# A change to a kernel

A Trainium2 kernel in raw Bass. Each change is traced through the code before it is run; then its result is given, and at the end why.

## The inputs

From the reference program:

~~~python
kernel_name = 'mk_xattn_ffn_d1_seqx_r8_0faba2'
~~~

The reference program's inputs, by name, type and shape:

~~~text
x: float32 [128, 64, 128]
ctx_1024: float32 [128, 64, 128]
L0_ffn_gate_w: float32 [8, 128]
L0_ffn_beta: float32 [8]
L0_ffn_gate_proj_w: float32 [8, 128, 256]
L0_ffn_up_proj_w: float32 [8, 128, 256]
L0_ffn_down_proj_w: float32 [8, 256, 128]
L0_ffn_shared_gate_w: float32 [1, 128, 256]
L0_ffn_shared_up_w: float32 [1, 128, 256]
L0_ffn_shared_down_w: float32 [1, 256, 128]
~~~

## The kernel

This version passes the check below.

~~~python
from contextlib import ExitStack
import concourse.bass as bass
from concourse import mybir
F32 = mybir.dt.float32
F32R = mybir.dt.float32r
BF16 = mybir.dt.bfloat16
U32 = mybir.dt.uint32
I32 = mybir.dt.int32
ALU = mybir.AluOpType
ACT = mybir.ActivationFunctionType
AX_X = mybir.AxisListType.X
P = 128
EPS = 1e-5
MASKED = -1e30
class Step:
    def __init__(self, engine, waits, issue, signal, by, ns, after, number):
        self.engine, self.issue, self.completion, self.by = engine, issue, signal, by
        self.waits = [t for t in waits if t is not None]
        self.ns, self.after, self.number = ns, after, number
class Program:
    LATENCY = 150
    DMA_LATENCY = 2200
    def __init__(self, nc, ctx):
        self.nc, self.ctx = nc, ctx
        self.steps = []
        self.order = {"pe": [], "act": [], "dve": [], "pool": [], "sp": []}
        self.sems, self.counts = {}, {}
        self.at_end = []
    def do(self, engine, waits, issue, signal, by=1, ns=100, after=None, late=0):
        if signal not in self.sems:
            self.sems[signal] = self.ctx.enter_context(self.nc.semaphore("s_" + signal))
            self.counts[signal] = 0
        self.counts[signal] += by
        self.steps.append(Step(engine, waits, issue, (signal, self.counts[signal]), by, ns, after,
                               len(self.steps) + late))
        return signal, self.counts[signal]
    def load(self, engine, waits, out, in_, signal):
        return self.do(engine, waits, lambda e: e.dma_start(out, in_), signal, 16, 60)
    def arrange(self):
        free = {name: 0 for name in self.order}
        known = {}
        waiting = {name: [] for name in self.order}
        for s in self.steps:
            waiting[s.engine].append(s)
        left = len(self.steps)
        while left:
            best = None
            for name, steps in waiting.items():
                seen = set()
                for s in steps[:160]:
                    if s.completion[0] in seen:
                        continue
                    seen.add(s.completion[0])
                    if any(t not in known for t in s.waits):
                        continue
                    start = max([free[name]] + [known[t] for t in s.waits])
                    if best is None or (start, s.number) < best[:2]:
                        best = (start, s.number, s)
            start, _, s = best
            free[s.engine] = start + s.ns
            known[s.completion] = start + s.ns + (self.DMA_LATENCY if s.by == 16 else self.LATENCY)
            waiting[s.engine].remove(s)
            self.order[s.engine].append(s)
            left -= 1
    def run(self, name, e):
        waited = {}
        for s in self.order[name]:
            for sem, count in s.waits:
                if waited.get(sem, 0) < count:
                    waited[sem] = count
                    e.wait_ge(self.sems[sem], count)
            s.issue(e).then_inc(self.sems[s.completion[0]], s.by)
            if s.after is not None:
                s.after(e)
        for sem, count in (t for engine, t in self.at_end if engine == name):
            e.wait_ge(self.sems[sem], count)
def build(nc, x, ctx_in, gate_w, beta, gate_proj, up_proj, down_proj, shared_gate, shared_up,
          shared_down, out, sorted_rows):
    B, T, D = x.shape
    E, _, M = gate_proj.shape
    N = B * T
    MC = M // P
    K = 2
    GT = 4
    GN = GT * P
    NB = GN // T
    G = N // GN
    SCALE = float(D) ** -0.5
    ROW = D + 1 + K
    LIST = N + P
    CHOICE = E * LIST + P
    TILES = (N + E * (P - 1)) // P
    NO_TOKEN = 1 << 24
    WN = 2 * (2 * M + MC * D)
    assert T == 64 and D == P and M == 2 * P
    x_rows = x.rearrange("b s d -> (b s) d").rearrange("(g t p) d -> g p t d", g=G, t=GT)
    out_flat = out.rearrange("b s d -> (b s) d")
    out_rows = out_flat.rearrange("(g t p) d -> g p t d", g=G, t=GT)
    ctx_rows = ctx_in.rearrange("b s d -> (b s) d").rearrange("(g t p) d -> g p t d", g=G, t=GT)
    with ExitStack() as ctx:
        prog = Program(nc, ctx)
        do, load = prog.do, prog.load
        def sb(name, shape, dt=F32):
            return ctx.enter_context(nc.sbuf_tensor(name, shape, dt))
        def bank(name):
            return ctx.enter_context(nc.psum_tensor(name, [P, 512], F32))
        ident = sb("ident", [P, P])
        ident_bf = sb("ident_bf", [P, P], BF16)
        ones_bf = sb("ones_bf", [P, P], BF16)
        before_bf = sb("before_bf", [P, P], BF16)
        last_row = sb("last_row", [P, P])
        mask = sb("mask", [P, GT, T], BF16)
        minus_half = sb("minus_half", [P, 2, GT])
        expert_number = sb("expert_number", [P, E])
        list_start = sb("list_start", [P, K, E])
        tile_number = sb("tile_number", [P, 1])
        choice_start = sb("choice_start", [P, K])
        ones_e = sb("ones_e", [P, E])
        padding = sb("padding", [P, ROW])
        beta_all = sb("beta_all", [P, E])
        WARM = 40
        warm = sb("warm", [P, 512], BF16)
        staged = sb("staged", [P, 3, 2 * M + MC * D])
        W = sb("W", [P, (E + 1) * WN], F32R)
        GU_HI, GU_LO, DN_HI, DN_LO = 0, 2 * M, 4 * M, 4 * M + MC * D
        router = sb("router", [E, D])
        router_T = sb("router_T", [D, E])
        router_hi = sb("router_hi", [D, E], F32R)
        router_lo = sb("router_lo", [D, E], F32R)
        x_sb = sb("x_sb", [P, 4, GT, D])
        c_sb = sb("c_sb", [P, 4, GT, D])
        stats = sb("stats", [P, 2, GT, 6])
        moments = sb("moments", [P, 2, 2, GT, 2])
        var_eps = sb("var_eps", [P, 2, 2, GT])
        rstd = sb("rstd", [P, 2, 2, GT])
        shift = sb("shift", [P, 2, 2, GT])
        xn = sb("xn", [P, GT, D])
        xn_T = sb("xn_T", [D, GN])
        ctx_T = sb("ctx_T", [D, NB, T])
        neg_max = sb("neg_max", [P, GT])
        exp_bias = sb("exp_bias", [P, GT])
        probs = sb("probs", [P, GT, T])
        row_sum = sb("row_sum", [P, GT])
        inv_sum = sb("inv_sum", [P, GT])
        probs_T = sb("probs_T", [P, GT, P])
        x2 = sb("x2", [P, 4, GT, D])
        rows = sb("rows", [P, 4, GT, ROW])
        xn2_hi = sb("xn2_hi", [D, 4, GN], F32R)
        xn2_lo = sb("xn2_lo", [D, 4, GN], F32R)
        biased = sb("biased", [P, GT, E])
        top8 = sb("top8", [P, GT, 8])
        top_index = sb("top_index", [P, GT, 8], U32)
        tanh_l = sb("tanh_l", [P, GT, E])
        tanh_c = sb("tanh_c", [P, GT, K])
        chosen = sb("chosen", [P, GT, K, E], BF16)
        list_next = sb("list_next", [P, K, E])
        picked = sb("picked", [P, GT, K, E])
        rank = sb("rank", [P, GT, K, E])
        slot_f = sb("slot_f", [P, GT, K])
        slot = sb("slot", [P, 4, GT, K], I32)
        th = sb("th", [P, MC, GN])
        gated = sb("gated", [P, MC, GN])
        hid = sb("hid", [P, MC, GN])
        hid_hi = sb("hid_hi", [P, MC, GN], F32R)
        hid_lo = sb("hid_lo", [P, MC, GN], F32R)
        y_T = sb("y_T", [D, GN])
        acc = sb("acc", [P, 2, GT, D])
        count = sb("count", [P, K, E])
        count_i = sb("count_i", [P, K, E], I32)
        tiles_i = sb("tiles_i", [P, K, E], I32)
        tiles_f = sb("tiles_f", [P, K, E])
        until = sb("until", [P, K, E])
        past = sb("past", [P, K, E])
        past_tiles = sb("past_tiles", [P, K, E])
        expert = sb("expert", [P, K])
        tiles_before = sb("tiles_before", [P, K])
        table = sb("table", [P, 2, K])
        table_row = sb("table_row", [1, 2 * K, P], I32)
        list_end = sb("list_end", [1, K, E], I32)
        NR = 16
        AHEAD = 6
        tile_in = sb("tile_in", [P, NR, ROW])
        tx_hi = sb("tx_hi", [D, 2, 2, P], F32R)
        tx_lo = sb("tx_lo", [D, 2, 2, P], F32R)
        t_silu = sb("t_silu", [P, 2, M])
        t_hid = sb("t_hid", [P, 2, 2, M])
        th_hi = sb("th_hi", [P, 2, 2 * M], F32R)
        th_lo = sb("th_lo", [P, 2, 2 * M], F32R)
        t_out = sb("t_out", [P, NR, D])
        gu_pair = [ctx.enter_context(nc.psum_tensor(f"gu_pair{i}", [P, 2, 512], F32)) for i in range(2)]
        banks = [gu_pair[i // 2][:, i % 2] for i in range(4)] + [bank(f"bank{i}")[:, :] for i in range(4, 8)]
        steps = [
            lambda e: e.memset(ident[:], 0.0),
            lambda e: e.affine_select(out=ident[:], in_=ident[:], compare_op=ALU.not_equal, fill=1.0,
                                      base=0, pattern=[[-1, P]], channel_multiplier=1),
            lambda e: e.tensor_copy(ident_bf[:], ident[:]),
            lambda e: e.memset(ones_bf[:], 1.0),
            lambda e: e.affine_select(out=before_bf[:], in_=ones_bf[:], compare_op=ALU.is_gt, fill=0.0,
                                      base=0, pattern=[[1, P]], channel_multiplier=-1),
            lambda e: e.memset(mask[:], 0.0)]
        for half in range(2):
            part = mask[half * T:(half + 1) * T]
            steps.append(lambda e, part=part: e.affine_select(
                out=part, in_=part, compare_op=ALU.is_ge, fill=MASKED, base=0,
                pattern=[[0, GT], [-1, T]], channel_multiplier=1))
        imprecise = dict(allow_small_or_imprecise_dtypes=True)
        steps += [
            lambda e: e.memset(minus_half[:], -0.5),
            lambda e: e.iota(expert_number[:], pattern=[[1, E]], base=0, channel_multiplier=0, **imprecise),
            lambda e: e.iota(list_start[:], pattern=[[0, K], [LIST, E]], base=0, channel_multiplier=0, **imprecise),
            lambda e: e.iota(tile_number[:], pattern=[[0, 1]], base=0, channel_multiplier=1, **imprecise),
            lambda e: e.memset(ones_e[:], 1.0),
            lambda e: e.memset(choice_start[:, 0:1], 0.0),
            lambda e: e.memset(choice_start[:, 1:2], float(CHOICE)),
            lambda e: e.memset(padding[:], 0.0),
            lambda e: e.memset(padding[:, D:D + 1].bitcast(I32), NO_TOKEN),
            lambda e: e.memset(last_row[:], 0.0),
            lambda e: e.affine_select(out=last_row[:], in_=last_row[:], compare_op=ALU.not_equal, fill=1.0,
                                      base=1 - P, pattern=[[0, P]], channel_multiplier=1)]
        constants = None
        for step in steps:
            constants = do("pool", [constants], step, "const")
        shifted = do("dve", [constants], lambda e: e.tensor_scalar(
            list_start[:, 1], list_start[:, 1], float(CHOICE), None, ALU.add), "list_start")
        shifted = do("dve", [shifted], lambda e: e.tensor_copy(list_next[:, :, :], list_start[:, :, :]), "list_start")
        done = {}
        def at(name, g):
            return done[name, g] if g >= 0 or (name, g) in done else None
        def load_group(g):
            done["x_in", g] = load("sp", [at("x2", g - 4)], x_sb[:, g % 4], x_rows[g], f"x_in{g % 4}")
            done["c_in", g] = load("sp", [at("attended", g - 4)], c_sb[:, g % 4], ctx_rows[g], f"c_in{g % 4}")
        t = do("dve", [], lambda e: e.memset(warm[:], 0.0), "warm")
        zeroed = do("dve", [], lambda e: e.memset(probs_T[:, :, :], 0.0), "zeroed")
        def wm(e):
            for _ in range(WARM):
                r = e.matmul(banks[7], warm[:, 0:P], warm[:], start=True, stop=True)
            return r
        warm_up = do("pe", [t], wm, "warm_up", ns=WARM * 213)
        load_group(0)
        router_in = load("sp", [], router[:], gate_w, "router_in")
        beta_in = load("sp", [], beta_all[:], beta.rearrange("(a e) -> a e", a=1).broadcast_to([P, E]), "beta_in")
        load_group(1)
        for k in range(K):
            padded = load("act", [constants], sorted_rows[k * CHOICE + E * LIST:(k + 1) * CHOICE, :],
                          padding[:], "padding_out")
        sources = [(gate_proj[i], up_proj[i], down_proj[i]) for i in range(E)] + [
            (shared_gate[0], shared_up[0], shared_down[0])]
        def load_weights(j, ex):
            b = j % 3
            free = [done.get(("w_lo", j - 3))]
            load("sp", free, staged[:, b, 0:M], sources[ex][0], f"w_in{b}")
            load("sp", free, staged[:, b, M:2 * M], sources[ex][1], f"w_in{b}")
            done["w_in", j] = load("sp", free, staged[:, b, 2 * M:].rearrange("p (c h) -> p c h", c=MC),
                                   sources[ex][2].rearrange("(c p) h -> p c h", c=MC), f"w_in{b}")
        def split_weights(j, ex):
            b, w = j % 3, ex * WN
            pieces = [(0, 2 * M, w + GU_HI, w + GU_LO), (2 * M, 2 * M + MC * D, w + DN_HI, w + DN_LO)]
            def hi(e):
                for a, z, h, _ in pieces:
                    r = e.activation(W[:, h:h + z - a], staged[:, b, a:z], ACT.Copy)
                return r
            h = do("act", [done["w_in", j]], hi, "w_hi", ns=900)
            def lo(e):
                for a, z, h, l in pieces:
                    r = e.tensor_tensor(W[:, l:l + z - a], staged[:, b, a:z],
                                        W[:, h:h + z - a].bitcast(F32), ALU.subtract)
                return r
            done["w_lo", j] = do("dve" if ex == E else "pool", [h], lo, f"w_lo{int(ex == E)}")
        r = do("pe", [router_in, constants],
               lambda e: e.transpose(banks[3][:, 0:E], router[:], ident[0:E, 0:E]), "router_T")
        r = do("dve", [r], lambda e: e.tensor_copy(router_T[:], banks[3][:, 0:E]), "router_T_copy")
        r = do("dve", [r], lambda e: e.tensor_copy(router_hi[:], router_T[:]), "router_hi")
        router_done = do("dve", [r], lambda e: e.tensor_tensor(
            router_lo[:], router_T[:], router_hi[:].bitcast(F32), ALU.subtract), "router_lo")
        LEAD = 2
        def moments_of(g, n, slot, src, waits):
            def st(e):
                for i in range(GT):
                    r = e.bn_stats(stats[:, n, i], src[:, i])
                return r
            a = do("dve", waits + [at(f"moments{n}", g - 1)], st, f"stats{n}", ns=820)
            def ag(e):
                for i in range(GT):
                    r = e.bn_aggr(moments[:, slot, n, i], stats[:, n, i])
                return r
            done[f"moments{n}", g] = do("dve", [a, at("shift", slot_user(slot, g, n))], ag, f"moments{n}", ns=310)
        def slot_user(slot, g, n):
            return (g - LEAD if n == 0 else g) - 2
        def norm_scales(r):
            n0 = 0 if r + LEAD < G else 1
            n1 = 2 if r >= 0 else 1
            s, h = r % 2, slice(n0, n1)
            waits = []
            if n0 == 0:
                waits.append(done["moments0", r + LEAD])
            if n1 == 2:
                waits.append(done["moments1", r])
            free = [at("normal0", r + LEAD - 2), at("normal1", r - 2)]
            c = do("dve", waits + [at("rstd", r - 2)], lambda e: e.tensor_scalar(
                var_eps[:, s, h], moments[:, s, h, :, 1], EPS, None, ALU.add), f"var_eps", ns=72)
            done["rstd", r] = c = do("pool", [c] + free, lambda e: e.tensor_tensor(
                rstd[:, s, h], var_eps[:, s, h], minus_half[:, h], ALU.pow), f"rstd", ns=960)
            done["shift", r] = do("dve", [c] + free, lambda e: e.scalar_tensor_tensor(
                out=shift[:, s, h], in0=moments[:, s, h, :, 0], scalar=-1.0, in1=rstd[:, s, h],
                op0=ALU.mult, op1=ALU.mult), f"shift", ns=72)
        def normalise(g, n, dst, src, waits):
            r = g - (LEAD if n == 0 else 0)
            def nm(e):
                for i in range(GT):
                    v = e.activation(dst[:, i], src[:, i], ACT.Identity, bias=shift[:, r % 2, n, i:i + 1],
                                     scale=rstd[:, r % 2, n, i:i + 1])
                return v
            done[f"normal{n}", g] = do("act", [done["shift", r]] + waits, nm, f"normal{n}", ns=1170)
        def query_moments(g):
            moments_of(g, 0, (g - LEAD) % 2, x_sb[:, g % 4], [done["x_in", g]])
        def group_steps(g):
            A, C, O, X, CT = banks[0:5]
            b4, b2 = g % 4, g % 2
            normalise(g, 0, xn, x_sb[:, b4], [at("xn_transposed", g - 1)])
            def tc(e):
                for i in range(GT):
                    r = e.transpose(CT[:, i * P:(i + 1) * P], c_sb[:, b4, i], ident[:])
                return r
            t = do("pe", [done["c_in", g], constants, at("ctx_T", g - 1)], tc, "ctx_transposed", ns=430)
            done["ctx_T", g] = do("act", [t, at("scores", g - 1)], lambda e: e.activation(
                ctx_T[:, :, :], CT[:, :].rearrange("p (b s) -> p b s", b=NB), ACT.Copy), "ctx_T", ns=520)
            def tx(e):
                for i in range(GT):
                    r = e.transpose(A[:, i * P:(i + 1) * P], xn[:, i], ident[:])
                return r
            t = done["xn_transposed", g] = do("pe", [done["normal0", g], at("exp", g - 1)], tx, "xn_transposed", ns=430)
            done["xn_T", g] = do("act", [t, at("scores", g - 1)],
                                 lambda e: e.activation(xn_T[:], A[:], ACT.Copy), "xn_T", ns=520)
            def sc(e):
                e.matmul(A[:, 0:GT * T], ident_bf[:], mask[:, :, :].rearrange("p t k -> p (t k)"),
                         start=True, stop=False, skip_group_check=True)
                for i in range(GT):
                    for half in range(2):
                        q = xn_T[:, i * P + half * T:i * P + (half + 1) * T]
                        r = e.matmul(A[half * T:(half + 1) * T, i * T:(i + 1) * T], q, ctx_T[:, 2 * i + half],
                                     start=False, stop=True, skip_group_check=True)
                return r
            done["scores", g] = do("pe", [done["xn_T", g], done["ctx_T", g]], sc, "scores", ns=1440)
            S = A[:, 0:GT * T].rearrange("p (t k) -> p t k", t=GT)
            mx = do("dve", [done["scores", g], at("exp_bias", g - 1)],
                    lambda e: e.tensor_reduce(neg_max[:], S, AX_X, ALU.max, negate=True), "row_max", ns=340)
            done["exp_bias", g] = do("dve", [mx, at("exp", g - 1)], lambda e: e.tensor_scalar(
                exp_bias[:], neg_max[:], SCALE, None, ALU.mult), "exp_bias", ns=72)
            def ex(e):
                for i in range(GT):
                    r = e.activation(probs[:, i], S[:, i], ACT.Exp, bias=exp_bias[:, i:i + 1], scale=SCALE,
                                     accum_out=row_sum[:, i:i + 1])
                return r
            done["exp", g] = do("act", [done["exp_bias", g], at("probs_transposed", g - 1), at("inv_sum", g - 1)],
                                ex, "exp", ns=1250)
            done["inv_sum", g] = do("dve", [done["exp", g], at("x2", g - 1)],
                                    lambda e: e.reciprocal(inv_sum[:], row_sum[:]), "inv_sum", ns=95)
            def tp(e):
                for i in range(GT):
                    for half in range(2):
                        h = slice(half * T, (half + 1) * T)
                        r = e.matmul(C[h, i * T:(i + 1) * T], probs[:, i], ident[:, h], start=True, stop=True, skip_group_check=True)
                return r
            t = done["probs_transposed", g] = do("pe", [done["exp", g], at("probs_T", g - 1)], tp, "probs_transposed", ns=430)
            def pc(e):
                for half in range(2):
                    h = slice(half * T, (half + 1) * T)
                    r = e.activation(probs_T[h, :, h], C[h, 0:GT * T].rearrange("p (t k) -> p t k", t=GT), ACT.Copy)
                return r
            done["probs_T", g] = do("act", [t, zeroed, at("attended", g - 1)], pc, "probs_T", ns=620)
            def pv(e):
                for i in range(GT):
                    r = e.matmul(O[:, i * D:(i + 1) * D], probs_T[:, i], c_sb[:, b4, i], start=True, stop=True)
                return r
            done["attended", g] = do("pe", [done["probs_T", g], at("x2", g - 1)], pv, "attended", ns=1280)
            def rs(e):
                for i in range(GT):
                    r = e.scalar_tensor_tensor(out=x2[:, b4, i], in0=O[:, i * D:(i + 1) * D],
                                               scalar=inv_sum[:, i:i + 1], in1=x_sb[:, b4, i],
                                               op0=ALU.mult, op1=ALU.add)
                return r
            done["x2", g] = do("dve", [done["attended", g], done["inv_sum", g], at("summed", g - 4)], rs, "x2", ns=1040)
            moments_of(g, 1, b2, x2[:, b4], [done["x2", g]])
            if g + LEAD < G:
                query_moments(g + LEAD)
            norm_scales(g)
            sent = at("scattered", g - 4)
            normalise(g, 1, rows[:, b4, :, 0:D], x2[:, b4], [sent, constants])
            done["token_number", g] = do("pool", [sent, constants], lambda e: e.iota(
                rows[:, b4, :, D:D + 1].bitcast(I32), pattern=[[P, GT], [0, 1]], base=g * GN,
                channel_multiplier=1), "token_number", ns=94)
            def tx2(e):
                for i in range(GT):
                    r = e.transpose(X[:, i * P:(i + 1) * P], rows[:, b4, i, 0:D], ident[:])
                return r
            t = do("pe", [done["normal1", g], router_done, at("rank", g - 1), at("list_next", g - 1)], tx2, "xn2_transposed", ns=430)
            hi = do("act", [t, at("up1", g - 4), at("xn2_lo", g - 4)],
                    lambda e: e.activation(xn2_hi[:, b4], X[:], ACT.Copy), "xn2_hi", ns=520)
            done["xn2_lo", g] = do("dve", [hi, at("up1", g - 4)], lambda e: e.tensor_tensor(
                xn2_lo[:, b4], X[:], xn2_hi[:, b4].bitcast(F32), ALU.subtract), "xn2_lo", ns=610)
            def lg(e):
                for i in range(GT):
                    s = slice(i * P, (i + 1) * P)
                    parts = ((xn2_hi, router_hi), (xn2_hi, router_lo), (xn2_lo, router_hi))
                    for j, (a, b) in enumerate(parts):
                        r = e.matmul(X[:, i * E:(i + 1) * E], a[:, b4, s], b[:], start=(j == 0), stop=(j == 2))
                return r
            t = do("pe", [done["xn2_lo", g]], lg, "logits_mm", ns=650)
            L = X[:, 0:GT * E].rearrange("p (t e) -> p t e", t=GT)
            a = do("dve", [t, beta_in, at("top_index", g - 1)], lambda e: e.tensor_tensor(
                biased[:, :, :], L,
                beta_all[:, :].rearrange("p (a e) -> p a e", a=1).broadcast_to([P, GT, E]), ALU.add), "biased", ns=102)
            th_l = done["tanh_logits", g] = do("act", [t, a, at("picked", g - 1)], lambda e: e.activation(
                tanh_l[:, :, :], L, ACT.Tanh, scale=0.5), "tanh_logits", ns=200)
            def mx8(e):
                for i in range(GT):
                    r = e.max(top8[:, i], biased[:, i])
                return r
            b = do("dve", [a], mx8, "top8", ns=310)
            def mi(e):
                for i in range(GT):
                    r = e.max_index(top_index[:, i], top8[:, i], biased[:, i])
                return r
            b = done["top_index", g] = do("dve", [b, at("one_hot", g - 1)], mi, "top_index", ns=310)
            hot = done["one_hot", g] = do("dve", [b, constants, at("rank_mm", g - 1), at("list_next", g - 1),
                                                  at("slot", g - 1)], lambda e: e.tensor_tensor(
                chosen[:, :, :, :],
                expert_number[:, :].rearrange("p (a c e) -> p a c e", a=1, c=1).broadcast_to([P, GT, K, E]),
                top_index[:, :, 0:K].rearrange("p t (k a) -> p t k a", a=1).broadcast_to([P, GT, K, E]),
                ALU.is_equal), "one_hot", ns=140)
            def rk(e):
                KE = K * E
                R = X[:, 64:64 + GT * KE]
                flat = chosen[:, :, :, :].rearrange("p t k e -> p t (k e)")
                e.matmul(R, before_bf[:], flat.rearrange("p t n -> p (t n)"), start=True, stop=False,
                         skip_group_check=True)
                for j in range(GT - 1):
                    e.matmul(R[:, (j + 1) * KE:].rearrange("p (t n) -> p t n", n=KE), ones_bf[:],
                             flat[:, j:j + 1].broadcast_to([P, GT - 1 - j, KE]), start=False, stop=False,
                             skip_group_check=True)
                return e.matmul(R.rearrange("p (t n) -> p t n", n=KE), last_row[:],
                                list_next[:, :, :].rearrange("p (a k) e -> p a (k e)", a=1).broadcast_to([P, GT, KE]),
                                start=False, stop=True, skip_group_check=True)
            done["rank_mm", g] = do("pe", [hot, at("list_next", g - 1), a, th_l, shifted], rk, "rank_mm", ns=450)
            p = done["picked", g] = do("dve", [hot, th_l, at("weights", g - 1)], lambda e: e.tensor_tensor(
                picked[:, :, :, :], chosen[:, :, :, :],
                tanh_l[:, :, :].rearrange("p t (a e) -> p t a e", a=1).broadcast_to([P, GT, K, E]), ALU.mult),
                "picked", ns=135)
            p = do("dve", [p, at("weights", g - 1)], lambda e: e.tensor_reduce(
                tanh_c[:, :, :], picked[:, :, :, :], AX_X, ALU.add), "tanh_chosen", ns=135)
            done["weights", g] = do("dve", [p, sent], lambda e: e.tensor_scalar(
                rows[:, b4, :, D + 1:D + 1 + K], tanh_c[:, :, :], 0.5, 0.5, ALU.mult, ALU.add), "weights", ns=72)
            R = X[:, 64:64 + GT * K * E].rearrange("p (t k e) -> p t k e", t=GT, k=K)
            t = done["rank", g] = do("dve", [done["rank_mm", g], at("slot", g - 1)], lambda e: e.tensor_tensor(
                rank[:, :, :, :], chosen[:, :, :, :], R, ALU.mult), "rank", ns=190)
            done["list_next", g] = do("dve", [done["rank_mm", g]], lambda e: e.tensor_tensor(
                list_next[:, :, :], chosen[:, GT - 1], R[:, GT - 1], ALU.add), "list_next", ns=140)
            t = do("dve", [t, at("slot", g - 1)], lambda e: e.tensor_reduce(
                slot_f[:, :, :], rank[:, :, :, :], AX_X, ALU.add), "slot_f", ns=135)
            done["slot", g] = do("dve", [t, sent], lambda e: e.tensor_copy(slot[:, b4], slot_f[:, :, :]), "slot", ns=75)
            waits = [done["slot", g], done["weights", g], done["normal1", g], done["token_number", g]]
            for i in range(GT):
                for k in range(K):
                    done["scattered", g] = do("pool", waits, lambda e, i=i, k=k: e.indirect_dma_start(
                        sorted_rows, bass.IndirectOffsetOnAxis(ap=slot[:, b4, i, k:k + 1], axis=0),
                        rows[:, b4, i, :], None), f"scattered{b4}", 16, 1040, late=400)
        def shared_steps(g):
            G0, U0, G1 = banks[5:8]
            b4, b2 = g % 4, g % 2
            for m in range(MC):
                gate, up = ((G0, U0), (G1, G0))[m]
                for k, dst, what in ((0, gate, "gate"), (1, up, "up")):
                    def mm(e, m=m, k=k, dst=dst):
                        c = E * WN + k * M + m * P
                        w = [W[:, c + GU_HI:c + GU_HI + P], W[:, c + GU_LO:c + GU_LO + P]]
                        parts = ((w[0], xn2_hi), (w[0], xn2_lo), (w[1], xn2_hi))
                        for j, (lhs, rhs) in enumerate(parts):
                            r = e.matmul(dst[:], lhs, rhs[:, b4], start=(j == 0), stop=(j == 2))
                        return r
                    free = {"gate0": at("hid1", g - 1), "up0": at("summed", g - 1),
                            "gate1": done["gated1", g - 1] if g else warm_up, "up1": done.get(("gated0", g))}[f"{what}{m}"]
                    done[f"{what}{m}", g] = do("pe", [done["xn2_lo", g], done["w_lo", 0], free], mm, f"{what}{m}", ns=650)
                t2 = done[f"tanh{m}", g] = do("act", [done[f"gate{m}", g], at(f"gated{m}", g - 1)], lambda e, m=m, gate=gate:
                    e.activation(th[:, m], gate[:], ACT.Tanh, scale=0.5), f"tanh{m}", ns=480)
                t2 = done[f"gated{m}", g] = do("dve", [t2, at(f"hid{m}", g - 1)], lambda e, m=m, gate=gate:
                    e.scalar_tensor_tensor(out=gated[:, m], in0=th[:, m], scalar=1.0, in1=gate[:],
                                           op0=ALU.add, op1=ALU.mult), f"gated{m}", ns=610)
            for m in range(MC):
                up = (U0, G0)[m]
                t2 = done[f"hid{m}", g] = do("dve", [done[f"gated{m}", g], done[f"up{m}", g], at(f"hid_lo{m}", g - 1)], lambda e, m=m, up=up:
                    e.tensor_tensor(hid[:, m], gated[:, m], up[:], ALU.mult), f"hid{m}", ns=610)
                t2 = do("act", [t2, at("down", g - 1)],
                        lambda e, m=m: e.activation(hid_hi[:, m], hid[:, m], ACT.Copy), f"hid_hi{m}", ns=560)
                done[f"hid_lo{m}", g] = do("dve", [t2, at("down", g - 1)], lambda e, m=m: e.tensor_tensor(
                    hid_lo[:, m], hid[:, m], hid_hi[:, m].bitcast(F32), ALU.subtract), f"hid_lo{m}", ns=610)
            def dn(e):
                j = 0
                for m in range(MC):
                    c = E * WN + m * D
                    w = [W[:, c + DN_HI:c + DN_HI + D], W[:, c + DN_LO:c + DN_LO + D]]
                    for lhs, rhs in ((w[0], hid_hi), (w[1], hid_hi), (w[0], hid_lo)):
                        r = e.matmul(U0[:], lhs, rhs[:, m], start=(j == 0), stop=(j == 5))
                        j += 1
                return r
            t = done["down", g] = do("pe", [done["hid_lo0", g], done["hid_lo1", g]], dn, "down", ns=1300)
            t = done["y_T", g] = do("act", [t, at("turned", g - 1)],
                                    lambda e: e.activation(y_T[:], U0[:], ACT.Copy, scale=0.5), "y_T", ns=520)
            def tu(e):
                for t in range(GT):
                    r = e.transpose(U0[:, t * P:(t + 1) * P], y_T[:, t * P:(t + 1) * P], ident[:])
                return r
            done["turned", g] = do("pe", [t], tu, "turned", ns=430)
            done["summed", g] = do("dve", [done["turned", g], at("stored", g - 2)], lambda e:
                e.tensor_tensor(acc[:, b2].rearrange("p t d -> p (t d)"), U0,
                                x2[:, b4].rearrange("p t d -> p (t d)"), ALU.add),
                "summed", ns=610)
            done["stored", g] = load("sp", [done["summed", g]], out_rows[g], acc[:, b2], f"stored{b2}")
        load_weights(0, E)
        split_weights(0, E)
        order = [E] + list(range(E))
        for g in range(LEAD):
            query_moments(g)
            norm_scales(g - LEAD)
        BEHIND = 3
        for g in range(G):
            if 2 <= g + 2 < G:
                load_group(g + 2)
            if 1 <= g <= E:
                load_weights(g, order[g])
                split_weights(g, order[g])
            if g >= BEHIND:
                shared_steps(g - BEHIND)
            group_steps(g)
        for g in range(G - BEHIND, G):
            shared_steps(g)
        last = G - 1
        X = banks[3]
        t = do("pe", [done["list_next", last], done["rank", last], done["slot", last]], lambda e: e.matmul(
            X[:, 0:K * E], last_row[:], list_next[:, :, :].rearrange("p k e -> p (k e)"), start=True, stop=True), "ends")
        ends_mm = X[:, 0:K * E].rearrange("p (k e) -> p k e", k=K)
        ends = do("dve", [t], lambda e: e.tensor_copy(list_end[:, :, :], ends_mm[0:1]), "table")
        t0 = do("dve", [t], lambda e: e.tensor_tensor(count[:, :, :], ends_mm, list_start[:, :, :], ALU.subtract), "table")
        t = do("dve", [t0], lambda e: e.tensor_scalar(count_i[:, :, :], count[:, :, :], float(P - 1), None, ALU.add), "table")
        t = do("dve", [t], lambda e: e.tensor_scalar(tiles_i[:, :, :], count_i[:, :, :], 7, None,
                                                     ALU.arith_shift_right), "table")
        t = do("dve", [t], lambda e: e.tensor_copy(tiles_f[:, :, :], tiles_i[:, :, :]), "table")
        for k in range(K):
            t = do("dve", [t], lambda e, k=k: e.tensor_tensor_scan(
                until[:, k], ones_e[:], tiles_f[:, k], 0.0, ALU.mult, ALU.add), "table")
        t = do("dve", [t], lambda e: e.tensor_scalar(past[:, :, :], until[:, :, :], tile_number[:, 0:1], None,
                                                     ALU.is_le), "table")
        u = do("dve", [t], lambda e: e.tensor_reduce(expert[:], past[:, :, :], AX_X, ALU.add), "table")
        t = do("dve", [t], lambda e: e.tensor_tensor(past_tiles[:, :, :], past[:, :, :], tiles_f[:, :, :], ALU.mult), "table")
        t = do("dve", [t], lambda e: e.tensor_reduce(tiles_before[:], past_tiles[:, :, :], AX_X, ALU.add), "table")
        t = do("dve", [t], lambda e: e.tensor_scalar(tiles_before[:], tiles_before[:], tile_number[:, 0:1], -float(P),
                                                     ALU.subtract, ALU.mult), "table")
        t = do("dve", [t, u], lambda e: e.scalar_tensor_tensor(
            out=table[:, 0], in0=expert[:], scalar=float(LIST), in1=tiles_before[:], op0=ALU.mult, op1=ALU.add), "table")
        t = do("dve", [t], lambda e: e.scalar_tensor_tensor(
            out=table[:, 0], in0=table[:, 0], scalar=float(E * LIST), in1=choice_start[:], op0=ALU.min, op1=ALU.add), "table")
        t = do("dve", [t], lambda e: e.tensor_scalar(table[:, 1], expert[:], float(E - 1), float(WN),
                                                     ALU.min, ALU.mult), "table")
        def tr(e):
            for i in range(2 * K):
                r = e.matmul(X[0:1, i * P:(i + 1) * P], table[:, i // K, i % K:i % K + 1], ident[:],
                             start=True, stop=True)
            return r
        t = do("pe", [t, t0, ends], tr, "table_T")
        table_done = do("dve", [t], lambda e: e.tensor_copy(
            table_row[:, :, :].rearrange("p n j -> p (n j)"), X[0:1, 0:2 * K * P]), "table")
        for k in range(K):
            for ex in range(E):
                def pad(e, k=k, ex=ex):
                    v = e.value_load(list_end[0:1, k, ex:ex + 1], min_val=0, max_val=K * CHOICE - P)
                    return e.dma_start(sorted_rows[bass.ds(v, P), :], padding[:])
                padded = do(("sp", "act")[ex % 2], [ends, constants], pad, f"padded{ex % 2}", 16)
                done["padded", ex % 2] = padded
        sorted_done = [done["scattered", g] for g in range(G - 4, G)] + [
            done["padded", 0], done["padded", 1], (("padding_out"), 32)]
        out_written = [done["stored", G - 1], done["stored", G - 2]]
        pairs = K * TILES // 2
        assert K * TILES % 2 == 0
        tok = {}
        def t_at(name, i):
            return tok[name, i] if i >= 0 else None
        def t_load(j):
            k, n = divmod(j, TILES)
            def ld(e):
                v = e.value_load(table_row[0:1, k, n:n + 1], min_val=0, max_val=K * CHOICE - P)
                return e.dma_start(tile_in[:, j % NR], sorted_rows[bass.ds(v, P), :])
            tok["t_in", j] = do("sp", [table_done] + sorted_done + [t_at("t_added", j - NR)], ld, f"t_in{j % NR}", 16, 1060)
        def t_transpose(i):
            def tr(e):
                for h in range(2):
                    r = e.transpose(banks[4][:, h * P:(h + 1) * P], tile_in[:, (2 * i + h) % NR, 0:D], ident[:])
                return r
            first = [done["ctx_T", last]] if i == 0 else []
            t = do("pe", [tok["t_in", 2 * i], tok["t_in", 2 * i + 1], t_at("tx_lo", i - 1)] + first, tr, "t_transposed", ns=215)
            src = banks[4][:, 0:2 * P].rearrange("p (h n) -> p h n", h=2)
            hi = do("act", [t, t_at("t_gate_up", i - 2), t_at("tx_lo", i - 2)],
                    lambda e: e.activation(tx_hi[:, i % 2], src, ACT.Copy), "tx_hi", ns=265)
            tok["tx_lo", i] = do("dve", [hi, t_at("t_gate_up", i - 2)], lambda e: e.tensor_tensor(
                tx_lo[:, i % 2], src, tx_hi[:, i % 2].bitcast(F32), ALU.subtract), "tx_lo", ns=340)
        offsets = {}
        def t_offsets(i):
            def ld(e):
                for h in range(2):
                    k, n = divmod(2 * i + h, TILES)
                    offsets[2 * i + h] = e.value_load(table_row[0:1, K + k, n:n + 1], min_val=0,
                                                      max_val=(E - 1) * WN)
            return ld
        def t_gate_up(i):
            gu = banks[0:2] if i % 2 else banks[2:4]
            earlier = {0: [done["w_lo", E], done["x2", last]], 1: [done["exp", last], done["probs_T", last]]}
            def mm(e):
                if i == 0:
                    t_offsets(0)(e)
                for h in range(2):
                    v = offsets[2 * i + h]
                    w = [W[:, bass.ds(v + GU_HI, 2 * M)], W[:, bass.ds(v + GU_LO, 2 * M)]]
                    for j, (lhs, rhs) in enumerate(((tx_hi, w[0]), (tx_lo, w[0]), (tx_hi, w[1]))):
                        r = e.matmul(gu[h][:], lhs[:, i % 2, h], rhs, start=(j == 0), stop=(j == 2))
                return r
            t = tok["t_gate_up", i] = do("pe", [tok["tx_lo", i], table_done, t_at("t_hid", i - 2)] +
                                         earlier.get(i, []), mm, "t_gate_up", ns=1300,
                                         after=t_offsets(i + 1) if i + 1 < pairs else None)
            g, u = pair_view[i % 2]
            t = do("act", [t, t_at("t_hid", i - 1), done["tanh1", last]], lambda e: e.activation(t_silu[:, :, :], g, ACT.Silu), "t_silu", ns=480)
            tok["t_hid", i] = do("dve", [t, t_at("th_transposed", i - 2)], lambda e: e.tensor_tensor(
                t_hid[:, i % 2], t_silu[:, :, :], u, ALU.mult), "t_hid", ns=610)
        def t_turn(i):
            H = banks[5 + i % 2]
            def tr(e):
                for h in range(2):
                    for m in range(MC):
                        c = (h * MC + m) * P
                        r = e.transpose(H[:, c:c + P], t_hid[:, i % 2, h, m * P:(m + 1) * P], ident[:])
                return r
            t = tok["th_transposed", i] = do("pe", [tok["t_hid", i], t_at("th_lo", i - 2), done["hid1", last], done["summed", last]], tr, "th_transposed", ns=430)
            hi = do("act", [t, t_at("t_down", i - 2), t_at("th_lo", i - 2)],
                    lambda e: e.activation(th_hi[:, i % 2], H[:], ACT.Copy), "th_hi", ns=480)
            tok["th_lo", i] = do("dve", [hi, t_at("t_down", i - 2)], lambda e: e.tensor_tensor(
                th_lo[:, i % 2], H[:], th_hi[:, i % 2].bitcast(F32), ALU.subtract), "th_lo", ns=610)
        def t_down(i):
            def mm(e):
                for h in range(2):
                    v = offsets.pop(2 * i + h)
                    j = 0
                    for m in range(MC):
                        c = (h * MC + m) * P
                        hi, lo = th_hi[:, i % 2, c:c + P], th_lo[:, i % 2, c:c + P]
                        w = [W[:, bass.ds(v + (DN_HI + m * D), D)], W[:, bass.ds(v + (DN_LO + m * D), D)]]
                        for lhs, rhs in ((hi, w[0]), (lo, w[0]), (hi, w[1])):
                            r = e.matmul(banks[7][:, h * D:(h + 1) * D], lhs, rhs, start=(j == 0), stop=(j == 5))
                            j += 1
                return r
            t = tok["t_down", i] = do("pe", [tok["th_lo", i], t_at("t_out", i - 1), done["gated1", last]], mm, "t_down", ns=1300)
            for h in range(2):
                n = 2 * i + h
                k = n // TILES
                a = do("act", [t, t_at("t_added", n - NR)], lambda e, n=n, h=h, k=k: e.activation(
                    t_out[:, n % NR], banks[7][:, h * D:(h + 1) * D], ACT.Copy,
                    scale=tile_in[:, n % NR, D + 1 + k:D + 2 + k]), "t_out", ns=255)
                tok["t_out", i] = a
                order = [tok["t_added", q] for q in range(TILES - NR, TILES)] if k else []
                tok["t_added", n] = do("pool", [a] + out_written + order, lambda e, n=n: e.indirect_dma_start(
                    out_flat, bass.IndirectOffsetOnAxis(ap=tile_in[:, n % NR, D:D + 1].bitcast(I32), axis=0),
                    t_out[:, n % NR], None, bounds_check=N - 1, oob_is_err=False, compute_op=ALU.add),
                    f"t_added{n % NR}", 16, 1040)
        pair_view = []
        for b in (gu_pair[1], gu_pair[0]):
            v = b[:, :, :]
            pair_view.append((v[:, :, 0:M], v[:, :, M:2 * M]))
        for j in range(AHEAD):
            t_load(j)
        t_transpose(0)
        for i in range(pairs + 2):
            if i < pairs:
                for j in (2 * i + AHEAD, 2 * i + AHEAD + 1):
                    if j < 2 * pairs:
                        t_load(j)
                t_gate_up(i)
            if 1 <= i <= pairs:
                t_turn(i - 1)
            if i + 1 < pairs:
                t_transpose(i + 1)
            if i >= 2:
                t_down(i - 2)
        for t in [tok["t_added", q] for q in range(2 * pairs - NR, 2 * pairs)]:
            prog.at_end.append(("pool", t))
        prog.arrange()
        block = ctx.enter_context(nc.Block())
        @block.sync
        def _(e):
            prog.run("sp", e)
        @block.gpsimd
        def _(e):
            prog.run("pool", e)
        @block.scalar
        def _(e):
            prog.run("act", e)
        @block.vector
        def _(e):
            prog.run("dve", e)
        @block.tensor
        def _(e):
            prog.run("pe", e)
_INS = ["x", "ctx_1024", "L0_ffn_gate_w", "L0_ffn_beta", "L0_ffn_gate_proj_w", "L0_ffn_up_proj_w", "L0_ffn_down_proj_w",
        "L0_ffn_shared_gate_w", "L0_ffn_shared_up_w", "L0_ffn_shared_down_w"]
def kernel(**inputs):
    import numpy as np
    import concourse.bacc as bacc
    from concourse.bass_utils import run_bass_kernel_spmd
    nc = bacc.Bacc("TRN2", target_bir_lowering=False, num_devices=1)
    arrays, args = {}, []
    for name in _INS:
        a = np.ascontiguousarray(inputs[name])
        arrays[name] = a
        args.append(nc.dram_tensor(name, a.shape, mybir.dt.from_np(a.dtype), kind="ExternalInput").ap())
    shape = inputs["x"].shape
    args.append(nc.dram_tensor("out", shape, F32, kind="ExternalOutput").ap())
    T, (E, D) = shape[0] * shape[1], inputs["L0_ffn_gate_w"].shape
    args.append(nc.dram_tensor("sorted_rows", (2 * (E * (T + P) + P), D + 3), F32).ap())
    build(nc, *args)
    return run_bass_kernel_spmd(nc, [arrays], core_ids=[0]).results[0]["out"]
~~~

## The check

Each version is built for the chip and then run in the instruction-level simulator with its race detector on. The run must end, and the outputs must be finite and agree with the reference within bounds. A version can fail by a data race, a semaphore race, a deadlock, NaN or inf, wrong values, a read of memory that it has not written, or a refusal by the build. The simulator fills memory that was never written with NaN and refuses most reads of bytes that still belong to an earlier tile.

## Change 1, to the kernel above

~~~diff
--- before.py
+++ after.py
@@ -122,7 +122,8 @@
         warm = sb("warm", [P, 512], BF16)
         staged = sb("staged", [P, 3, 2 * M + MC * D])
         W = sb("W", [P, (E + 1) * WN], F32R)
-        GU_HI, GU_LO, DN_HI, DN_LO = 0, 2 * M, 4 * M, 4 * M + MC * D
+        GU_HI, GU_LO = 0, 2 * M
+        DN_HI, DN_LO = 4 * M, 4 * M + D
         router = sb("router", [E, D])
         router_T = sb("router_T", [D, E])
         router_hi = sb("router_hi", [D, E], F32R)
@@ -180,12 +181,14 @@
         NR = 16
         AHEAD = 6
         tile_in = sb("tile_in", [P, NR, ROW])
-        tx_hi = sb("tx_hi", [D, 2, 2, P], F32R)
-        tx_lo = sb("tx_lo", [D, 2, 2, P], F32R)
+        TX = 3
+        tx_hi = sb("tx_hi", [D, TX, 2, P], F32R)
+        tx_lo = sb("tx_lo", [D, TX, 2, P], F32R)
         t_silu = sb("t_silu", [P, 2, M])
         t_hid = sb("t_hid", [P, 2, 2, M])
         th_hi = sb("th_hi", [P, 2, 2 * M], F32R)
         th_lo = sb("th_lo", [P, 2, 2 * M], F32R)
+        t_part = sb("t_part", [P, NR, D])
         t_out = sb("t_out", [P, NR, D])
         gu_pair = [ctx.enter_context(nc.psum_tensor(f"gu_pair{i}", [P, 2, 512], F32)) for i in range(2)]
         banks = [gu_pair[i // 2][:, i % 2] for i in range(4)] + [bank(f"bank{i}")[:, :] for i in range(4, 8)]
@@ -254,17 +257,19 @@
                                    sources[ex][2].rearrange("(c p) h -> p c h", c=MC), f"w_in{b}")
         def split_weights(j, ex):
             b, w = j % 3, ex * WN
-            pieces = [(0, 2 * M, w + GU_HI, w + GU_LO), (2 * M, 2 * M + MC * D, w + DN_HI, w + DN_LO)]
+            def parts(v):
+                dn = W[:, w + DN_HI:w + WN].rearrange("p (c n h) -> p c n h", c=MC, n=2)
+                return {"gu_hi": W[:, w + GU_HI:w + GU_HI + 2 * M], "gu_lo": W[:, w + GU_LO:w + GU_LO + 2 * M],
+                        "dn_hi": dn[:, :, 0], "dn_lo": dn[:, :, 1]}[v]
+            gu = staged[:, b, 0:2 * M]
+            dn = staged[:, b, 2 * M:].rearrange("p (c h) -> p c h", c=MC)
             def hi(e):
-                for a, z, h, _ in pieces:
-                    r = e.activation(W[:, h:h + z - a], staged[:, b, a:z], ACT.Copy)
-                return r
+                e.activation(parts("gu_hi"), gu, ACT.Copy)
+                return e.activation(parts("dn_hi"), dn, ACT.Copy)
             h = do("act", [done["w_in", j]], hi, "w_hi", ns=900)
             def lo(e):
-                for a, z, h, l in pieces:
-                    r = e.tensor_tensor(W[:, l:l + z - a], staged[:, b, a:z],
-                                        W[:, h:h + z - a].bitcast(F32), ALU.subtract)
-                return r
+                e.tensor_tensor(parts("gu_lo"), gu, parts("gu_hi").bitcast(F32), ALU.subtract)
+                return e.tensor_tensor(parts("dn_lo"), dn, parts("dn_hi").bitcast(F32), ALU.subtract)
             done["w_lo", j] = do("dve" if ex == E else "pool", [h], lo, f"w_lo{int(ex == E)}")
         r = do("pe", [router_in, constants],
                lambda e: e.transpose(banks[3][:, 0:E], router[:], ident[0:E, 0:E]), "router_T")
@@ -496,7 +501,7 @@
             def dn(e):
                 j = 0
                 for m in range(MC):
-                    c = E * WN + m * D
+                    c = E * WN + m * 2 * D
                     w = [W[:, c + DN_HI:c + DN_HI + D], W[:, c + DN_LO:c + DN_LO + D]]
                     for lhs, rhs in ((w[0], hid_hi), (w[1], hid_hi), (w[0], hid_lo)):
                         r = e.matmul(U0[:], lhs, rhs[:, m], start=(j == 0), stop=(j == 5))
@@ -597,10 +602,10 @@
             first = [done["ctx_T", last]] if i == 0 else []
             t = do("pe", [tok["t_in", 2 * i], tok["t_in", 2 * i + 1], t_at("tx_lo", i - 1)] + first, tr, "t_transposed", ns=215)
             src = banks[4][:, 0:2 * P].rearrange("p (h n) -> p h n", h=2)
-            hi = do("act", [t, t_at("t_gate_up", i - 2), t_at("tx_lo", i - 2)],
-                    lambda e: e.activation(tx_hi[:, i % 2], src, ACT.Copy), "tx_hi", ns=265)
-            tok["tx_lo", i] = do("dve", [hi, t_at("t_gate_up", i - 2)], lambda e: e.tensor_tensor(
-                tx_lo[:, i % 2], src, tx_hi[:, i % 2].bitcast(F32), ALU.subtract), "tx_lo", ns=340)
+            hi = do("act", [t, t_at("t_gate_up", i - TX), t_at("tx_lo", i - TX)],
+                    lambda e: e.activation(tx_hi[:, i % TX], src, ACT.Copy), "tx_hi", ns=265)
+            tok["tx_lo", i] = do("dve", [hi, t_at("t_gate_up", i - TX)], lambda e: e.tensor_tensor(
+                tx_lo[:, i % TX], src, tx_hi[:, i % TX].bitcast(F32), ALU.subtract), "tx_lo", ns=340)
         offsets = {}
         def t_offsets(i):
             def ld(e):
@@ -619,7 +624,7 @@
                     v = offsets[2 * i + h]
                     w = [W[:, bass.ds(v + GU_HI, 2 * M)], W[:, bass.ds(v + GU_LO, 2 * M)]]
                     for j, (lhs, rhs) in enumerate(((tx_hi, w[0]), (tx_lo, w[0]), (tx_hi, w[1]))):
-                        r = e.matmul(gu[h][:], lhs[:, i % 2, h], rhs, start=(j == 0), stop=(j == 2))
+                        r = e.matmul(gu[h][:], lhs[:, i % TX, h], rhs, start=(j == 0), stop=(j == 2))
                 return r
             t = tok["t_gate_up", i] = do("pe", [tok["tx_lo", i], table_done, t_at("t_hid", i - 2)] +
                                          earlier.get(i, []), mm, "t_gate_up", ns=1300,
@@ -642,25 +647,33 @@
             tok["th_lo", i] = do("dve", [hi, t_at("t_down", i - 2)], lambda e: e.tensor_tensor(
                 th_lo[:, i % 2], H[:], th_hi[:, i % 2].bitcast(F32), ALU.subtract), "th_lo", ns=610)
         def t_down(i):
+            Y = banks[7]
             def mm(e):
                 for h in range(2):
                     v = offsets.pop(2 * i + h)
-                    j = 0
+                    y = Y[:, h * 2 * D:(h + 1) * 2 * D]
                     for m in range(MC):
                         c = (h * MC + m) * P
-                        hi, lo = th_hi[:, i % 2, c:c + P], th_lo[:, i % 2, c:c + P]
-                        w = [W[:, bass.ds(v + (DN_HI + m * D), D)], W[:, bass.ds(v + (DN_LO + m * D), D)]]
-                        for lhs, rhs in ((hi, w[0]), (lo, w[0]), (hi, w[1])):
-                            r = e.matmul(banks[7][:, h * D:(h + 1) * D], lhs, rhs, start=(j == 0), stop=(j == 5))
-                            j += 1
-                return r
-            t = tok["t_down", i] = do("pe", [tok["th_lo", i], t_at("t_out", i - 1), done["gated1", last]], mm, "t_down", ns=1300)
-            for h in range(2):
+                        w = v + (DN_HI + m * 2 * D)
+                        e.matmul(y, th_hi[:, i % 2, c:c + P], W[:, bass.ds(w, 2 * D)], start=(m == 0), stop=False,
+                                 skip_group_check=True)
+                        r = e.matmul(y[:, 0:D], th_lo[:, i % 2, c:c + P], W[:, bass.ds(w, D)], start=False,
+                                     stop=(m == MC - 1), skip_group_check=True)
+                return r
+            t = tok["t_down", i] = do("pe", [tok["th_lo", i], t_at("t_out", i - 1), done["gated1", last]], mm, "t_down", ns=860)
+            def half(h):
                 n = 2 * i + h
                 k = n // TILES
-                a = do("act", [t, t_at("t_added", n - NR)], lambda e, n=n, h=h, k=k: e.activation(
-                    t_out[:, n % NR], banks[7][:, h * D:(h + 1) * D], ACT.Copy,
-                    scale=tile_in[:, n % NR, D + 1 + k:D + 2 + k]), "t_out", ns=255)
+                return n, k, Y[:, h * 2 * D:(h + 1) * 2 * D], tile_in[:, n % NR, D + 1 + k:D + 2 + k]
+            for h in range(2):
+                n, k, y, weight = half(h)
+                part = do("act", [t, t_at("t_added", n - NR)], lambda e, n=n, y=y, weight=weight: e.activation(
+                    t_part[:, n % NR], y[:, 0:D], ACT.Copy, scale=weight), "t_part", ns=255)
+            for h in range(2):
+                n, k, y, weight = half(h)
+                a = do("dve", [part, t_at("t_added", n - NR)], lambda e, n=n, y=y, weight=weight: e.scalar_tensor_tensor(
+                    out=t_out[:, n % NR], in0=y[:, D:2 * D], scalar=weight, in1=t_part[:, n % NR],
+                    op0=ALU.mult, op1=ALU.add), "t_out", ns=200)
                 tok["t_out", i] = a
                 order = [tok["t_added", q] for q in range(TILES - NR, TILES)] if k else []
                 tok["t_added", n] = do("pool", [a] + out_written + order, lambda e, n=n: e.indirect_dma_start(
@@ -674,6 +687,7 @@
         for j in range(AHEAD):
             t_load(j)
         t_transpose(0)
+        t_transpose(1)
         for i in range(pairs + 2):
             if i < pairs:
                 for j in (2 * i + AHEAD, 2 * i + AHEAD + 1):
@@ -682,8 +696,8 @@
                 t_gate_up(i)
             if 1 <= i <= pairs:
                 t_turn(i - 1)
-            if i + 1 < pairs:
-                t_transpose(i + 1)
+            if i + 2 < pairs:
+                t_transpose(i + 2)
             if i >= 2:
                 t_down(i - 2)
         for t in [tok["t_added", q] for q in range(2 * pairs - NR, 2 * pairs)]:
~~~

### Trace

1. The hunks in the diff's order.
- `DN_LO` moves from `4*M + MC*D` to `4*M + D`, so hi and lo down weights interleave per chunk in `W`.
- `tx_hi` and `tx_lo` grow from 2 to `TX = 3` slots. `t_part` [P, 16, D] is new.
- `split_weights` writes and reads `W` through `parts`, with 3-D views for the down part.
- The shared `dn` uses stride `m * 2 * D`.
- `t_transpose` and `t_gate_up` index by `i % TX`, and `t_transpose` waits on `i - TX`.
- `t_down` issues wide matmuls into bank 7 (256 columns per half). ACT writes `t_part` (new semaphore `t_part`), and DVE now writes `t_out`.
- `t_transpose(1)` is hoisted and the loop issues `t_transpose(i + 2)`.

2. Weight layout. M = 256, D = 128 and MC = 2 give WN = 2*(512 + 256) = 1536. DN_HI = 1024, so `W[:, w + DN_HI:w + WN]` is 512 elements = (c 2)(n 2)(h 128). Chunk 0 hi lies at 1024, lo at 1152; chunk 1 hi at 1280, lo at 1408. The shared path with m = 1 has c = E*WN + 256, so hi is at 1280 and lo at 1408, which matches. Routed: `w = v + (DN_HI + m * 2 * D)` gives 1024 and 1280, and `ds(w, 2 * D)` ends at 1536 = WN for m = 1. No old `m * D` use is left.

3. Operands of the split. `staged[:, b, 2 * M:]` viewed as [P, 2, 128] meets `dn[:, :, 0]` of shape [P, 2, 128] with step 256. Partitions stay in dim 0. The bitcast F32R to F32 keeps the element size. Is one increment on the second of two instructions enough? On ACT and DVE the queue is strict FIFO, and the two writes are disjoint. On Pool each core takes its instructions in turn, and the last one completes only when all eight cores are done with it. So each core's share of the first is finished as well. `parts` closes over its own call's `w`. Closed.

4. Space, since about 10 KiB is added. `top8` needs at least 8 experts, and `R = X[:, 64:...]` needs 4E <= 64. With E = 8, bytes per partition are as follows.
- Constants through `warm`: about 4056.
- `staged` 9216, `W` 9*1536*4 = 55296, router about 608: running total 69176.
- `x_sb` and `c_sb` 16384; stats group 512; `xn`, `xn_T`, `ctx_T` 6144; probabilities and sums about 3136: 95352.
- `x2` 8192, `rows` 8384, `xn2_*` 16384, routing about 1400: 129712.
- `th` to `hid_lo` 20480, `y_T` 2048, `acc` 4096, table group about 2900: 159236.
- `tile_in` 8384, `tx_*` 6144, `t_silu` 2048, `t_hid` and `th_*` 12288: 188100.
- `t_part` and `t_out` 16384: about 204500.
The Trainium skill's SBUF page gives about 208 KiB = 212992 usable, so roughly 8 KiB remains. E = 16 would add another 49152 for `W` and could not have fitted before the change either. One more semaphore on top of roughly 130 is below the 256 on the core, of which some are reserved.

5. The tx ring. Writer `tx_hi(i)` on ACT waits on `t_gate_up(i-3)` and `tx_lo(i-3)`; `tx_lo(i)` waits on `t_gate_up(i-3)`. For i = 0, 1, 2 the slots are 0, 1, 2 with no wait; i = 3 reuses slot 0 after gate_up(0). The reader uses `lhs[:, i % TX, h]`, the same slot. Bank 4: transposes(1) on PE waits on `tx_lo(0)`, which itself waited for `tx_hi(0)`, so both readers have left the bank. For i = 0 the wait on `ctx_T` of the last group releases CT.

6. Does the hoist ask for a token not yet made? Initially loads 0 to 5 exist; transpose(1) needs 2 and 3. In trip i, `t_transpose(i+2)` needs loads 2i+4 and 2i+5, while loads up to 2i+7 exist, and it needs gate_up(i-1), already made. On the last useful trip, i = pairs-3, it makes pair pairs-1, so all pairs are covered. Load 2i+7 needs `t_added(2i-9)`, made by t_down(i-5), earlier than t_down(i-3) of the previous trip.

7. Can the rearranged queues deadlock? `arrange` places a step only once all its waits are in `known`, so the merged order is an order in which everything can run. Every wait names a step created earlier, so the oldest step left is always a candidate and `best` is never None. Steps of one signal keep their order through `seen`.

8. t_down accumulation in bank 7. h = 0 writes columns 0:256 and h = 1 writes 256:512. For h = 0, m = 0: a wide matmul with start clears the bank's bits and writes hi*[w_hi | w_lo]. Then lo*w_hi goes with start False on columns 0:128, where the bits are set, and adds. m = 1 adds both. For h = 1, m = 0: start clears the bits of the whole bank, columns 0:256 included. Does that lose h = 0? The Trainium skill's PSUM page says bits are cleared, not data, and h = 0 receives no later matmul before it is read. So h = 0 stands. Columns 0:128 hold hi*w_hi + lo*w_hi, columns 128:256 hold hi*w_lo; the sum is the old three products.

9. Stop flags. Columns 128:256 never get a matmul with stop=True. The same page says `last_mm` has no observable effect, and a synchronised read in the middle of a group is allowed. Both matmuls pass `skip_group_check=True`. How the check treats an unstopped region with that flag is not printed; a small doubt stays, with no line in the code that fails. Widths: 256 columns stay in one bank, and the F32R moving operand at a register offset has the form that `t_gate_up` uses with 512 columns.

10. Bank 7 readers. ACT part h = 0 and h = 1 wait on `t`. `part` after the first loop is the h = 1 token. Both DVE steps wait on that token, so both ACT reads are complete before DVE touches the bank: no ACT against DVE collision. The next t_down waits on `t_at("t_out", i - 1)`, the h = 1 DVE step; its count covers h = 0. For i = 0, `gated1` of the last group frees G1, and the tanh read of G1 precedes that step. The wider footprint stays within bank 7.

11. DVE operands. `in0=y[:, D:2 * D]` is PSUM, the scalar is a `tile_in` [P, 1] column, and in1 is `t_part` in SBUF. One PSUM tensor input is legal. Both start at partition 0, with fp32 everywhere. Result: w*(hi*w_lo) + w*(rest). The old ACT scale used the same column D+1+k.

12. Slot reuse. For n = 16, ACT waits on `t_added(0)` before rewriting `t_part` slot 0. t_added(0) follows DVE t_out(0), which read that slot. DVE waits on the same token before `t_out` slot 0. `t_load(16)` waits on t_added(0), which follows both the ACT and DVE reads of `tile_in` slot 0. Is the DMA into `tile_in` ordered before DVE's new read? t_in -> transpose -> tx -> gate_up -> hid -> turn -> th_lo -> t_down -> part -> DVE, all by semaphores. Closed.

13. Offsets. gate_up steps keep their PE order; t_down(i) depends on gate_up(i) through t_hid, so `offsets.pop(2 * i + h)` finds its value. Each half now builds fewer register expressions. The lambdas bind n, y and weight as defaults.

14. Weighing. No fault was found. The riskiest new access is DVE's read of bank 7 columns 128:256 and 384:512. It is closed against ACT by the wait on `part` and against PE by `t_at("t_out", i - 1)`. The remaining doubts are the unstopped columns and the estimated space margin. The forecast is a pass.

Verdict before the run: it passes the check (chance of passing: 88 in 100).

### Result

The version passed the check.

## Why change 1 passed

A near version failed with a data race:

~~~text
PsumBankConflict: PSUM bank conflict (core 0): DVE READ(bank7) and the earlier Activation READ(bank7) both use PSUM bank 7, partitions 0-31, and nothing orders them: the earlier instruction is Activation instruction #404 and engine DVE is only synchronized with Activation instructions through #403.
Prior Instruction I-4495 : ACT Activation out=[dt.float32@t_part_set+128:[[2048, 128], [1, 128]]] in=[dt.float32@bank7_set+256:[[512, 128], [1, 128]], 0, dt.float32@tile_in_set+260:[[2096, 128], [1, 1]], 0] func=ActivationFunctionType.Copy  update:S[s_t_part]++1
[cut]
~~~

From that version to this one:

~~~diff
--- before.py
+++ after.py
@@ -182,6 +182,7 @@
         AHEAD = 6
         tile_in = sb("tile_in", [P, NR, ROW])
-        tx_hi = sb("tx_hi", [D, 2, 2, P], F32R)
-        tx_lo = sb("tx_lo", [D, 2, 2, P], F32R)
+        TX = 3
+        tx_hi = sb("tx_hi", [D, TX, 2, P], F32R)
+        tx_lo = sb("tx_lo", [D, TX, 2, P], F32R)
         t_silu = sb("t_silu", [P, 2, M])
         t_hid = sb("t_hid", [P, 2, 2, M])
@@ -602,8 +603,8 @@
             t = do("pe", [tok["t_in", 2 * i], tok["t_in", 2 * i + 1], t_at("tx_lo", i - 1)] + first, tr, "t_transposed", ns=215)
             src = banks[4][:, 0:2 * P].rearrange("p (h n) -> p h n", h=2)
-            hi = do("act", [t, t_at("t_gate_up", i - 2), t_at("tx_lo", i - 2)],
-                    lambda e: e.activation(tx_hi[:, i % 2], src, ACT.Copy), "tx_hi", ns=265)
-            tok["tx_lo", i] = do("dve", [hi, t_at("t_gate_up", i - 2)], lambda e: e.tensor_tensor(
-                tx_lo[:, i % 2], src, tx_hi[:, i % 2].bitcast(F32), ALU.subtract), "tx_lo", ns=340)
+            hi = do("act", [t, t_at("t_gate_up", i - TX), t_at("tx_lo", i - TX)],
+                    lambda e: e.activation(tx_hi[:, i % TX], src, ACT.Copy), "tx_hi", ns=265)
+            tok["tx_lo", i] = do("dve", [hi, t_at("t_gate_up", i - TX)], lambda e: e.tensor_tensor(
+                tx_lo[:, i % TX], src, tx_hi[:, i % TX].bitcast(F32), ALU.subtract), "tx_lo", ns=340)
         offsets = {}
         def t_offsets(i):
@@ -624,5 +625,5 @@
                     w = [W[:, bass.ds(v + GU_HI, 2 * M)], W[:, bass.ds(v + GU_LO, 2 * M)]]
                     for j, (lhs, rhs) in enumerate(((tx_hi, w[0]), (tx_lo, w[0]), (tx_hi, w[1]))):
-                        r = e.matmul(gu[h][:], lhs[:, i % 2, h], rhs, start=(j == 0), stop=(j == 2))
+                        r = e.matmul(gu[h][:], lhs[:, i % TX, h], rhs, start=(j == 0), stop=(j == 2))
                 return r
             t = tok["t_gate_up", i] = do("pe", [tok["tx_lo", i], table_done, t_at("t_hid", i - 2)] +
@@ -661,12 +662,15 @@
                 return r
             t = tok["t_down", i] = do("pe", [tok["th_lo", i], t_at("t_out", i - 1), done["gated1", last]], mm, "t_down", ns=860)
-            for h in range(2):
+            def half(h):
                 n = 2 * i + h
                 k = n // TILES
-                y = Y[:, h * 2 * D:(h + 1) * 2 * D]
-                weight = tile_in[:, n % NR, D + 1 + k:D + 2 + k]
-                a = do("act", [t, t_at("t_added", n - NR)], lambda e, n=n, y=y, weight=weight: e.activation(
+                return n, k, Y[:, h * 2 * D:(h + 1) * 2 * D], tile_in[:, n % NR, D + 1 + k:D + 2 + k]
+            for h in range(2):
+                n, k, y, weight = half(h)
+                part = do("act", [t, t_at("t_added", n - NR)], lambda e, n=n, y=y, weight=weight: e.activation(
                     t_part[:, n % NR], y[:, 0:D], ACT.Copy, scale=weight), "t_part", ns=255)
-                a = do("dve", [a, t_at("t_added", n - NR)], lambda e, n=n, y=y, weight=weight: e.scalar_tensor_tensor(
+            for h in range(2):
+                n, k, y, weight = half(h)
+                a = do("dve", [part, t_at("t_added", n - NR)], lambda e, n=n, y=y, weight=weight: e.scalar_tensor_tensor(
                     out=t_out[:, n % NR], in0=y[:, D:2 * D], scalar=weight, in1=t_part[:, n % NR],
                     op0=ALU.mult, op1=ALU.add), "t_out", ns=200)
@@ -684,4 +688,5 @@
             t_load(j)
         t_transpose(0)
+        t_transpose(1)
         for i in range(pairs + 2):
             if i < pairs:
@@ -692,6 +697,6 @@
             if 1 <= i <= pairs:
                 t_turn(i - 1)
-            if i + 1 < pairs:
-                t_transpose(i + 1)
+            if i + 2 < pairs:
+                t_transpose(i + 2)
             if i >= 2:
                 t_down(i - 2)
~~~

The easiest place to break is bank 7, which two engines now read: ACT reads `y[:, 0:D]` into `t_part`, and DVE reads `y[:, D:2 * D]` into `t_out`. The columns are disjoint, but they share one bank and the same partitions. The Trainium skill's PSUM page states that ScalarE and VectorE reads of one bank and quadrant collide, disjoint columns included.

This version issues both ACT steps in a first loop. `part` then holds the h = 1 token, and both DVE steps wait with `do("dve", [part, t_at("t_added", n - NR)]`. The count of `t_part` covers h = 0 too. So no DVE read starts before both ACT reads are complete. PE is held off by `t_at("t_out", i - 1)`.

In the near version a single loop made one ACT step and one DVE step per half, and DVE waited on `a` of its own half. The DVE read for h = 0 was therefore free to run beside the ACT read for h = 1. The message shows this: DVE is synchronized with Activation only through #403, while the earlier reader is #404. That ACT read is `bank7_set+256`, column 256, the h = 1 half. The DVE read is likely the h = 0 one; the printed part gives no offset for it.

On a chip. No chip run of this version is shown, and a pass in the simulator leaves that open.

The trace in hindsight. The forecast was right. Step 10 decided it: it named `part` as the h = 1 token and concluded "no ACT against DVE collision".



The result settles the check's handling of the unstopped columns in step 9 and the space estimate in step 4.

To carry over. When a change makes ACT and DVE both read one PSUM bank and quadrant, check that each DVE read is ordered against every ACT read there, not just the one that feeds it, even where the columns differ.
